# A change to a kernel

A Trainium2 kernel in raw Bass. Each change is traced through the code before it is run; then its result is given, and at the end why.

## The inputs

The reference program's inputs, by name, type and shape:

~~~text
L0_attn_x: float32 [16, 256, 128]
L0_attn_Wq: float32 [128, 128]
L0_attn_bq: float32 [128]
L0_attn_Wk: float32 [128, 32]
L0_attn_bk: float32 [32]
L0_attn_Wv: float32 [128, 32]
L0_attn_bv: float32 [32]
L0_attn_Wo: float32 [128, 128]
L0_attn_bo: float32 [128]
L0_ffn_gate_w: float32 [8, 128]
L0_ffn_experts_gate_up: float32 [8, 352, 128]
L0_ffn_experts_down: float32 [8, 128, 176]
L0_ffn_shared_gate_w: float32 [352, 128]
L0_ffn_shared_up_w: float32 [352, 128]
L0_ffn_shared_down_w: float32 [128, 352]
L0_ffn_shared_expert_gate_w: float32 [1, 128]
L1_attn_W_DQ: float32 [128, 32]
L1_attn_b_DQ: float32 [32]
L1_attn_W_UQ: float32 [32, 1024]
L1_attn_b_UQ: float32 [1024]
L1_attn_W_DKV: float32 [128, 32]
L1_attn_b_DKV: float32 [32]
L1_attn_W_UK: float32 [32, 1024]
L1_attn_b_UK: float32 [1024]
L1_attn_W_UV: float32 [32, 1024]
L1_attn_b_UV: float32 [1024]
L1_attn_W_QR: float32 [32, 256]
L1_attn_b_QR: float32 [256]
L1_attn_W_KR: float32 [128, 32]
L1_attn_b_KR: float32 [32]
L1_attn_W_O: float32 [1024, 128]
L1_attn_b_O: float32 [128]
L1_ffn_W1: float32 [128, 32]
L1_ffn_b1: float32 [32]
L1_ffn_W2: float32 [32, 8]
L1_ffn_b2: float32 [8]
L1_ffn_Wa: float32 [8, 128, 512]
L1_ffn_Wb: float32 [8, 512, 128]
~~~

## The kernel

This version passes the check below. Parts that the changes do not touch are left out, as marked.

~~~python
from collections import namedtuple
from contextlib import ExitStack
import numpy as np
import concourse.bass as bass
from concourse import mybir
F32 = mybir.dt.float32
F32R = mybir.dt.float32r
I32 = mybir.dt.int32
ALU = mybir.AluOpType
ACT = mybir.ActivationFunctionType
AX = mybir.AxisListType
P = 128
H = 128
NB, SEQ = 16, 256
NT = NB * SEQ // P
TPB = SEQ // P
# ... lines 17 to 23 left out
NH0, NKV0, HD0 = 16, 4, 8
GQ0 = NH0 // NKV0
SC0 = float(HD0) ** -0.5
# ... lines 27 to 35 left out
def wait(eng, sem, value, start=0):
    if not (isinstance(value, int) and value <= 0):
        eng.wait_ge(sem, start + value)
def by_parity(eng, step):
    step(0, 0)
    step(1, 1)
    with eng.Fori(1, NC // 2) as i:
        step(2 * i, 0)
        step(2 * i + 1, 1)
class Chain:
    def __init__(self, eng, sem, start=0):
        self.eng, self.sem, self.start, self.base, self.n = eng, sem, start, 0, 0
    def link(self, ins):
        self.n += 1
        ins.then_inc(self.sem, 1)
        self.eng.wait_ge(self.sem, self.start + self.base + self.n)
SMALL = dict(wqs=GQ0 * P, wks=P, wv=NKV0 * HD0, bqk=GQ0 + 1, bvb=NKV0 * HD0, wo=H, bo=H, masks=8, w1=RH1, b1=1, w2=E1, b2=E1,
             diag=NB, rev=E1, wdqs=P, wkap=DC1 + DR1, wckv=DC1, b1q=1, b1k=1, bckv=DC1, bo1=H, gw=GC, eps=1, ident=P, ones=P,
             pool=NB)
# ... lines 55 to 57 left out
def program(nc, a, out, stages):
    ctx = ExitStack()
    with ctx:
# ... lines 61 to 64 left out
        PS = ctx.enter_context(nc.psum_tensor("PS", [P, 8, 512], F32))
        def bank(k, n=1):
            return PS[:, k:k + n, :].rearrange("p b n -> p (b n)")
# ... lines 68 to 83 left out
        IDX = sb("IDX", [P, NB * TOP1], I32)
# ... lines 85 to 90 left out
        T = {}
        for name, n in SMALL.items():
            T[name] = small(n)
        T = names(T)
        wstage = small(2 * TPC * NG0)
        VA = small(512).rearrange("p (u k g d) -> p u k g d", u=2, k=2, g=4)
        XTB = small(512).rearrange("p (u n) -> p u n", u=2)
# ... lines 98 to 100 left out
        rev, ident, ones = T.rev, T.ident, T.ones
        block = ctx.enter_context(nc.Block())
        FFN0 = "stats_done dve_chain gate_chain rstd_in xn tr xt xhi xlo lg_pe lg_dve p_max p_exp w_all ws wt_pe wt_hi wt_lo g_pe u_pe w_pe silu prod gated h_hi h_lo down acc_copied back x_new st_new"
        FFN1 = ("stats_done dve_chain rt_chain sub rstd_in xn tr xt w_in0 w_in1 w_in2 r_pe r_act r_dve idx gelu u_pe z_pe acc_chain sum "
                "back x_half x_new st_new")
        BOTH = ("stats_done dve_chain m_chain r_chain rstd_in xn tr xt xtb kv qh qs kx v s_pe smax mm mt st_pe "
                "exp av os ot ao aot_pe aot out x_new st_new zero")
        kinds = {"f0": FFN0, "f1": FFN1, "a0": BOTH + " k_chain q qx ksz qs2",
                 "a1": BOTH + " kp_pe kp_hi kp_lo mtc raw_in prep_pe prep_copy negsel"}
        SEMS = {kind: sems(kind, which) for kind, which in kinds.items() if kind in stages}
        ST = [SEMS[kind] for kind in stages]
        tiles0, runs = MT0 * NC, {"f0": NC, "f1": NB, "a0": NB, "a1": NB}
        TOTAL = {
            "f0": dict({x: NC for x in "xn tr xt xhi xlo lg_pe lg_dve ws wt_pe wt_hi wt_lo acc_copied back x_new st_new".split()},
                       **{x: tiles0 for x in "g_pe u_pe w_pe silu prod gated h_hi h_lo down".split()},
                       stats_done=1, rstd_in=1, p_max=1, p_exp=2),
            "f1": dict({x: NC for x in "xn tr xt".split()}, **{x: NB for x in "sum back x_half x_new st_new".split()},
                       gelu=6 * NB, u_pe=6 * NB, z_pe=3 * NB, acc_chain=2 * NB, w_in0=32 * NB, w_in1=32 * NB, w_in2=32 * NB,
# ... lines 119 to 134 left out
        def norm_dve(n, hilo):
            S, D = ST[n], counts(n)
            v = nc.vector
            sem, count = x_done(n)
            v.wait_ge(sem, count)
            ch = Chain(v, S.dve_chain, D.dve_chain)
            me, mo, ve, vo = STAT[:, :, 1], STAT[:, :, 4], STAT[:, :, 2], STAT[:, :, 5]
            ch.link(v.tensor_tensor(LN[:, 0, :], me, mo, ALU.add))
            ch.link(v.tensor_tensor(LN[:, 1, :], me, mo, ALU.subtract))
            ch.link(v.scalar_tensor_tensor(LN[:, 1, :], LN[:, 1, :], H / 4.0, LN[:, 1, :], ALU.mult, ALU.mult))
            ch.link(v.tensor_tensor(LN[:, 2, :], ve, vo, ALU.add))
            v.tensor_tensor(LN[:, 2, :], LN[:, 1, :], LN[:, 2, :], ALU.add).then_inc(S.stats_done, 1)
# ... lines 147 to 150 left out
            def chunk_step(c, u):
                wait(v, S.tr, c - 1, D.tr)
                for t in range(TPC):
                    k = c * TPC + t
                    last = v.tensor_scalar(XN[:, u, t:t + 1, :], X[:, bass.ds(k, 1), :], RSTD[:, bass.ds(k, 1)],
                                           NBIAS[:, bass.ds(k, 1)], ALU.mult, ALU.add)
# ... lines 157 to 165 left out
        def norm_pe(n, hilo):
            S, D = ST[n], counts(n)
            pe = nc.tensor
            def chunk_step(c, u):
                pe.wait_ge(S.xn, D.xn + c + 1)
                wait(pe, S.xlo if hilo else S.xt, c - 1, D.xlo if hilo else D.xt)
                for t in range(TPC):
                    last = pe.transpose(bank(u)[:, t * P:(t + 1) * P], XN[:, u, t, :], ident)
                last.then_inc(S.tr, 1)
                if hilo:
                    pe.wait_ge(S.xt, D.xt + c + 1)
                    wait(pe, S.lg_dve, c - 1, D.lg_dve)
                    for t in range(TPC):
                        last = pe.matmul(bank(2 + u)[:, t * GC:(t + 1) * GC], XTC[:, u, t * P:(t + 1) * P], T.gw,
# ... lines 180 to 182 left out
        def norm_act(n, kind):
# ... lines 184 to 186 left out
            act.activation(LN[:, 3, :], LN[:, 2, :], ACT.Sqrt, scale=1.0 / H, bias=T.eps).then_inc(S.rstd_in, 1)
            def chunk_step(c, u):
                act.wait_ge(S.tr, D.tr + c + 1)
                if kind == "f0":
                    wait(act, S.lg_pe, c - 1, D.lg_pe)
                    act.activation(XTC[:, u, :], bank(u), ACT.Copy).then_inc(S.xt, 1)
                    act.activation(XHI[:, bass.ds(c * 512, 512)], bank(u), ACT.Copy).then_inc(S.xhi, 1)
                elif kind == "f1":
                    for h in range(2):
                        last = act.activation(XT[:, bass.ds((2 * c + h) * SEQ, SEQ)], bank(u)[:, h * SEQ:(h + 1) * SEQ],
                                              ACT.Copy, accum_out=POOL[:, bass.ds(2 * c + h, 1)])
                    last.then_inc(S.xt, 1)
                else:
                    act.activation(XT[:, bass.ds(c * 512, 512)], bank(u), ACT.Copy).then_inc(S.xt, 1)
            by_parity(act, chunk_step)
        POOL = T.pool
# ... lines 203 to 224 left out
        def f0_dve(n):
# ... lines 226 to 234 left out
            ch.link(v.tensor_reduce(T1, PR, AX.X, ALU.add))
# ... lines 236 to 238 left out
            for k in range(TOP0):
# ... lines 240 to 244 left out
                if k == 0:
                    ch.link(v.tensor_copy(OH, EQ))
                    ch.link(v.scalar_tensor_tensor(P2.rearrange("p t e -> p (t e)"), EQ.rearrange("p t e -> p (t e)"), -2.0,
                                                   PR.rearrange("p t e -> p (t e)"), ALU.mult, ALU.add))
                    src = P2
                else:
                    ch.link(v.tensor_tensor(OH, OH, EQ, ALU.add))
            ch.link(v.tensor_tensor(WALL[:, :, 0:E0], PR, OH, ALU.mult))
            ch.link(v.tensor_scalar(SG, SG, 1.0, None, ALU.add))
# ... lines 254 to 269 left out
            def back(c):
                v.wait_ge(S.back, D.back + c + 1)
                xs = X[:, bass.ds(c * TPC, TPC), :]
                v.tensor_tensor(xs, xs, bank(7).rearrange("p (t h) -> p t h", t=TPC), ALU.add).then_inc(S.x_new, 1)
                v.wait_ge(S.x_new, D.x_new + c + 1)
# ... lines 275 to 277 left out
            def chunk(c, first):
                for m in range(MT0):
# ... lines 280 to 289 left out
                    elif not first:
# ... lines 291 to 294 left out
            with v.Fori(1, NC) as c:
# ... lines 296 to 298 left out
        def f0_act(n):
# ... lines 300 to 306 left out
            def chunk_step(c, u):
                act.wait_ge(S.wt_pe, D.wt_pe + c + 1)
                act.activation(WTS[0:NG0, bass.ds(c * 512, 512)], bank(u)[0:NG0, :], ACT.Copy).then_inc(S.wt_hi, 1)
            by_parity(act, chunk_step)
            def high(c, m):
# ... lines 312 to 314 left out
                act.activation(HH[:, m % 2, :], GAT[:, m % 2, :], ACT.Copy).then_inc(S.h_hi, 1)
            def acc_copy(c):
                act.wait_ge(S.down, D.down + MT0 * c + MT0)
                wait(act, S.back, c, D.back)
                act.activation(ACC, bank(6), ACT.Copy, scale=0.5).then_inc(S.acc_copied, 1)
            def chunk(c, first):
                for m in range(MT0):
# ... lines 322 to 327 left out
                    elif not first:
# ... lines 329 to 332 left out
            with act.Fori(1, NC) as c:
# ... lines 334 to 336 left out
        def f0_pe(n):
# ... lines 338 to 340 left out
            def chunk_step(c, u):
# ... lines 342 to 345 left out
                for t in range(TPC):
                    last = pe.transpose(bank(u)[0:NG0, t * P:(t + 1) * P], WS[:, u, t, :], ident)
# ... lines 348 to 351 left out
            def product(out, w, m, c, sem):
# ... lines 353 to 355 left out
                last.then_inc(sem, 1)
# ... lines 357 to 374 left out
            def back(c):
                pe.wait_ge(S.acc_copied, D.acc_copied + c + 1)
                wait(pe, S.x_new, c, D.x_new)
                for t in range(TPC):
                    last = pe.transpose(bank(7)[:, t * P:(t + 1) * P], ACC[:, t * P:(t + 1) * P], ident)
                last.then_inc(S.back, 1)
            def chunk(c, first):
                for m in range(MT0):
# ... lines 383 to 385 left out
                    elif not first:
# ... lines 387 to 390 left out
            with pe.Fori(1, NC) as c:
# ... lines 392 to 395 left out
        def att(n):
# ... lines 397 to 399 left out
            B.nS = B.nh
# ... lines 401 to 405 left out
            B.MM1 = ar(5120, 32).rearrange("p (k r h) -> p k r h", k=2, r=2)
            B.KAP = ar(5376, SEQ)
# ... lines 408 to 413 left out
            B.QX = XN.rearrange("p u t h -> p (u t h)")[:, 0:1024]
            B.MH = RR[:, 0:32]
            if one:
                B.KS = XHI.rearrange("p (u h k) -> p u h k", u=2, h=8)
                B.KH = XLO[:, 0:1024]
                B.QS = XLO[:, 1024:1536].rearrange("p (u q) -> p u q", u=2)
                B.QH = XLO[:, 1536:1792]
                B.MTC = XLO[:, 1792:2048]
                B.NEG = XLO[:, 2048:3072].rearrange("p (h k) -> p h k", h=8)
            else:
                B.QS = XHI[:, 0:2048].rearrange("p (u j q) -> p u j q", u=2, j=4)
                B.KS = XHI[:, 2048:4096].rearrange("p (u g k) -> p u g k", u=2, g=4)
                B.QH = XLO[:, 0:1024]
                B.QS2 = XLO[:, 1024:2048]
# ... lines 428 to 438 stand in the diff
            g = nc.gpsimd
            sem, count = x_done(n)
            g.wait_ge(sem, count)
            if B.one:
                g.memset(B.MTC.bitcast(F32), 0.0).then_inc(S.zero, 1)
                g.wait_ge(S.zero, 1)
                g.wait_ge(S.prep_copy, 3)
                g.memset(B.KAP[DC1 + DR1:KAP, :], 1.0).then_inc(S.zero, 1)
            else:
                g.memset(B.MM, 0.0).then_inc(S.zero, 1)
            g.wait_ge(S.zero, 2 if B.one else 1)
            g.wait_ge(S.xt, NC)
            def copy(b, u):
                wait(g, S.kv if B.one else S.q, b - 1)
                g.tensor_copy(XTB[:, u, :], XT[:, bass.ds(b * SEQ, SEQ)]).then_inc(S.xtb, 1)
            copy(0, 0)
            copy(1, 1)
            with g.Fori(1, NB // 2) as i:
                copy(2 * i, 0)
                copy(2 * i + 1, 1)
        def att_pe(n):
            B = att(n)
            S = B.S
            pe = nc.tensor
            norm_pe(n, False)
            pe.wait_ge(S.xt, NC)
            if B.one:
                prep_pe(B)
                pe.wait_ge(S.negsel, 1)
# ... lines 468 to 485 stand in the diff
                    pe.matmul(bank(6)[0:DC1 + DR1, 0:SEQ], T.wkap, x, start=True, stop=True)
                    pe.matmul(bank(6)[:, SEQ:2 * SEQ], T.wdqs, x, start=True, stop=True)
# ... lines 488 to 508 stand in the diff
                last.then_inc(S.kp_pe, 1)
            def scores(b, u, m):
                if m == 0:
                    pe.wait_ge(S.qs, b + 1)
                    if B.one:
                        pe.wait_ge(S.kp_lo, 2 * b + 2)
                    else:
                        pe.wait_ge(S.ksz, b + 1)
                wait(pe, S.smax, B.nS * b + m - 1)
                if B.one:
                    k, hp = divmod(m, 4)
                    lhs, rhs = B.QS[:, u, k * P:(k + 1) * P], B.KS[:, u, 2 * hp:2 * hp + 2, :]
                else:
                    k, j, gp = m // 8, m // 2 % 4, m % 2
                    lhs, rhs = B.QS[:, u, j, k * P:(k + 1) * P], B.KS[:, u, 2 * gp:2 * gp + 2, :]
                pe.matmul(bank(m % 2), lhs, rhs, start=True, stop=True).then_inc(S.s_pe, 1)
            def scores_t(b, u, m):
                if m == 0:
                    pe.wait_ge(S.mtc if B.one else S.qs2, b + 1)
                wait(pe, S.exp, B.nS * b + m - 1)
                if B.one:
                    hp, k = divmod(m, 2)
                    for i in range(2):
                        o = bank(2 + m % 2)[:, i * SEQ:(i + 1) * SEQ]
                        pe.matmul(o, B.KS[:, u, 2 * hp + i, k * P:(k + 1) * P], B.QS[:, u, :], start=True, stop=False)
                        last = pe.matmul(o, B.NEG[:, 2 * hp + i, :], B.MTC, start=False, stop=True)
                    last.then_inc(S.st_pe, 1)
                else:
                    g, k, jp = m // 4, m // 2 % 2, m % 2
                    pe.matmul(bank(2 + m % 2), B.KS[:, u, g, k * P:(k + 1) * P], B.QS2[:, jp * 512:(jp + 1) * 512],
                              start=True, stop=True).then_inc(S.st_pe, 1)
            def values(b, u, g, more):
                pe.wait_ge(S.exp, B.nS * b + 4 * g + 4)
                if g == 0:
                    pe.wait_ge(S.v, b + (2 if more else 1))
                    pe.wait_ge(S.kx, b + (2 if more else 1))
                    if B.one and more:
                        pe.wait_ge(S.qh, b + 2)
                    wait(pe, S.x_new, b)
                    wait(pe, S.aot, b)
                for k in range(2):
                    for j in range(4):
                        if B.one:
                            pe.matmul(bank(6)[32 * j:32 * j + 32, g * SEQ:(g + 1) * SEQ], VA[:, u, k, 0, :], B.PT[:, g % 2, k, j, :],
                                      start=(k == 0), stop=(k == 1), skip_group_check=True)
                        else:
                            last = pe.matmul(bank(6, 2)[32 * j:32 * j + 32, g * SEQ:(g + 1) * SEQ], VA[:, u, k, g, :],
                                             B.PT[:, g % 2, k, j, :], start=(k == 0), stop=(k == 1), skip_group_check=True)
                if B.one:
                    for k in range(2):
                        for j in range(4):
                            last = pe.matmul(bank(7)[32 * j:32 * j + 32, g * SEQ:(g + 1) * SEQ], ones[:, 0:32],
                                             B.PT[:, g % 2, k, j, :], start=(k == 0), stop=(k == 1), skip_group_check=True)
                last.then_inc(S.av, 1)
            def turn(b, more):
                pe.wait_ge(S.os, b + 1)
                if more:
                    if B.one:
                        pe.wait_ge(S.kp_lo, 2 * b + 4)
                    else:
                        pe.wait_ge(S.qx, 2 * b + 4)
                for k in range(2):
                    for g in range(4):
                        last = pe.transpose(bank(4 + k)[:, g * P:(g + 1) * P], B.OS[:, g * SEQ + k * P:g * SEQ + (k + 1) * P], ident)
                last.then_inc(S.ot, 1)
            def turn_back(b):
                pe.wait_ge(S.ao, b + 1)
                n_ = 2 if B.one else 1
                for g in range(n_):
                    for k in range(2):
                        last = pe.transpose(bank(6)[:, g * SEQ + k * P:g * SEQ + (k + 1) * P],
                                            B.AO[:, (k * n_ + g) * P:(k * n_ + g + 1) * P], ident)
                last.then_inc(S.aot_pe, 1)
            def project_out(b):
                pe.wait_ge(S.aot, b + 1)
                for k in range(2):
                    o = bank(7)[:, k * P:(k + 1) * P]
                    if B.one:
                        for g in range(2):
                            pe.matmul(o, B.AOT[:, g * SEQ + k * P:g * SEQ + (k + 1) * P], cg[:, g * H:(g + 1) * H],
                                      start=(g == 0), stop=False)
                    else:
                        pe.matmul(o, B.AOT[:, k * P:(k + 1) * P], T.wo, start=True, stop=False)
                    last = pe.matmul(o, ones[0:1, :], (cb if B.one else T.bo)[0:1, :], start=False, stop=True)
                last.then_inc(S.out, 1)
# ... lines 594 to 616 stand in the diff
                        turn(b, more)
                    elif what == "back":
                        turn_back(b)
                    elif what == "out":
                        project_out(b)
            project(0, 0)
            if B.one:
                head_keys(0, 0)
# ... lines 625 to 630 stand in the diff
        def att_act(n):
            B = att(n)
            S = B.S
            act = nc.scalar
            norm_act(n, "a")
            if B.one:
                prep_act(B)
            def keys(b):
                act.wait_ge(S.kv, b + 1)
                if B.one:
                    wait(act, S.kp_pe, 2 * b)
                    act.activation(B.KAP[0:DC1 + DR1, :], bank(6)[0:DC1 + DR1, 0:SEQ], ACT.Identity, bias=T.b1k[0:DC1 + DR1, :])\
                        .then_inc(S.kx, 1)
                    wait(act, S.qs, b)
                    act.activation(B.QX[:, 0:SEQ], bank(6)[:, SEQ:2 * SEQ], ACT.Identity, bias=T.b1q)
                    act.activation(B.QH, bank(6)[:, SEQ:2 * SEQ], ACT.Identity, bias=T.b1q).then_inc(S.qh, 1)
                else:
                    wait(act, S.ksz, b)
                    act.activation(B.KX, bank(6)[:, 0:SEQ], ACT.Identity, bias=T.bqk[:, 4:5])
                    act.activation(B.KH, bank(6)[:, 0:SEQ], ACT.Identity, bias=T.bqk[:, 4:5]).then_inc(S.kx, 1)
            def queries(b):
                act.wait_ge(S.q, b + 1)
                wait(act, S.qs, b)
                for j in range(2):
                    last = act.activation(B.QX[:, j * SEQ:(j + 1) * SEQ], bank(4)[:, j * SEQ:(j + 1) * SEQ], ACT.Identity,
                                          bias=T.bqk[:, j:j + 1])
                last.then_inc(S.qx, 1)
                act.wait_ge(S.qx, 2 * b + 2)
                act.activation(B.QH, B.QX, ACT.Copy).then_inc(S.qh, 1)
            def head_keys(b, r):
                act.wait_ge(S.kp_pe, 2 * b + r + 1)
                wait(act, S.kp_lo, 2 * b + r)
                act.activation(B.KH, bank(4, 2), ACT.Copy).then_inc(S.kp_hi, 1)
            def exps(b, m):
                act.wait_ge(S.st_pe, B.nS * b + m + 1)
                if m % 4 == 0:
                    wait(act, S.av, B.nG * b + m // 4 - 1)
                if B.one:
                    hp, k = divmod(m, 2)
                    o = B.PT[:, hp // 2, k, hp % 2 * 2:hp % 2 * 2 + 2, :]
                else:
                    g, k, jp = m // 4, m // 2 % 2, m % 2
                    o = B.PT[:, g % 2, k, 2 * jp:2 * jp + 2, :]
                act.activation(o, bank(2 + m % 2).rearrange("p (j q) -> p j q", j=2), ACT.Exp, scale=B.scale).then_inc(S.exp, 1)
            def body(b, u, more):
# ... lines 676 to 692 stand in the diff
                act.activation(B.OS, bank(6, 2), ACT.Copy).then_inc(S.os, 1)
                act.wait_ge(S.aot_pe, b + 1)
# ... lines 695 to 706 stand in the diff
            S = B.S
            v = nc.vector
            norm_dve(n, False)
            if B.one:
                prep_dve(B)
            rchain = Chain(v, S.r_chain)
            mchain = Chain(v, S.m_chain)
            kchain = None if B.one else Chain(v, S.k_chain)
            def vals(b, u):
# ... lines 716 to 726 stand in the diff
                v.wait_ge(S.q, b + 1)
                for j in range(2, 4):
                    last = v.tensor_scalar(B.QX[:, j * SEQ:(j + 1) * SEQ], bank(5)[:, (j - 2) * SEQ:(j - 1) * SEQ],
                                           T.bqk[:, j:j + 1], None, ALU.add)
                last.then_inc(S.qx, 1)
            def stacks(b, u):
                v.wait_ge(S.qh, b + 1)
                if B.one:
                    v.scalar_tensor_tensor(B.QS[:, u, :], B.QH.bitcast(F32), T.masks[:, 6:7], B.QX[:, 0:SEQ], ALU.mult, ALU.add)\
                        .then_inc(S.qs, 1)
                    return
                v.scalar_tensor_tensor(B.QS[:, u, :, :].rearrange("p j q -> p (j q)"), B.QH.bitcast(F32), T.masks[:, 0:1], B.QX,
                                       ALU.mult, ALU.add).then_inc(S.qs, 1)
            def key_stacks(b, u):
                v.wait_ge(S.kx, b + 1)
                kchain.base, kchain.n = b, 0
                kchain.link(v.scalar_tensor_tensor(B.KSF, B.KH.bitcast(F32), T.masks[:, 1:2], B.KX, ALU.mult, ALU.add))
                for g in range(4):
                    last = v.tensor_scalar(B.KS[:, u, g, :], B.KSF, T.masks[:, 2 + g:3 + g], None, ALU.mult)
                last.then_inc(S.ksz, 1)
            def head_keys(b, u, r):
                v.wait_ge(S.kp_hi, 2 * b + r + 1)
                v.scalar_tensor_tensor(B.KS[:, u, 4 * r:4 * r + 4, :].rearrange("p h k -> p (h k)"), B.KH.bitcast(F32),
                                       T.masks[:, 7:8], bank(4, 2), ALU.mult, ALU.add).then_inc(S.kp_lo, 1)
            def smax(b, m):
                v.wait_ge(S.s_pe, B.nS * b + m + 1)
                v.tensor_reduce(B.MX[:, 2 * m:2 * m + 2], bank(m % 2).rearrange("p (h k) -> p h k", h=2), AX.X, ALU.max)\
                    .then_inc(S.smax, 1)
            def maxima(b):
                v.wait_ge(S.smax, B.nS * (b + 1))
                wait(v, S.mt, b)
                mchain.base, mchain.n = b, 0
                n_ = 2 * B.nS
                mchain.link(v.tensor_copy(B.MH[:, 0:n_], B.MX[:, 0:n_]))
                if B.one:
                    hi, lo = B.MM1[:, :, 0, :], B.MM1[:, :, 1, :]
                    mh, mx = (z[:, 0:n_].rearrange("p (k h) -> p k h", k=2) for z in (B.MH.bitcast(F32), B.MX))
                else:
                    mm = B.MM.rearrange("p (n c) -> p n c", c=32)
                    hi, lo = mm[:, :, 24], mm[:, :, 25]
                    mh, mx = B.MH.bitcast(F32), B.MX
                v.tensor_copy(hi, mh)
                v.tensor_tensor(lo, mx, mh, ALU.subtract).then_inc(S.mm, 1)
            def normalise(b):
                v.wait_ge(S.ot, b + 1)
                wait(v, S.aot_pe, b)
                rchain.base, rchain.n = b, 0
                if B.one:
                    t = bank(4, 2).rearrange("p (k x j i) -> p k x j i", k=2, x=4, j=4)
                    for k in range(2):
                        last = v.reciprocal(B.RD[:, k * 8:(k + 1) * 8], bank(4 + k)[:, 256:512].rearrange("p (x i) -> p x i", i=32)[:, :, 0])
                    rchain.link(last)
                    for k in range(2):
                        last = v.tensor_tensor(B.AO[:, k * 256:(k + 1) * 256].rearrange("p (x i) -> p x i", i=32),
                                               bank(4 + k)[:, 0:256].rearrange("p (x i) -> p x i", i=32),
                                               B.RD[:, k * 8:(k + 1) * 8].unsqueeze(2).to_broadcast([P, 8, 32]), ALU.mult)
                else:
                    for k in range(2):
                        last = v.reciprocal(B.RD[:, k * 16:(k + 1) * 16], bank(4 + k).rearrange("p (x i) -> p x i", i=32)[:, :, HD0])
                    rchain.link(last)
                    for k in range(2):
                        last = v.tensor_tensor(B.AO[:, k * P:(k + 1) * P].rearrange("p (x i) -> p x i", i=HD0),
                                               bank(4 + k).rearrange("p (x i) -> p x i", i=32)[:, :, 0:HD0],
                                               B.RD[:, k * 16:(k + 1) * 16].unsqueeze(2).to_broadcast([P, 16, HD0]), ALU.mult)
                last.then_inc(S.ao, 1)
            def add(b):
                v.wait_ge(S.out, b + 1)
                xs = X[:, bass.ds(b * TPB, TPB), :]
                v.tensor_tensor(xs, xs, bank(7)[:, 0:TPB * H].rearrange("p (t h) -> p t h", t=TPB), ALU.add).then_inc(S.x_new, 1)
                v.wait_ge(S.x_new, b + 1)
# ... lines 797 to 837 stand in the diff
            maxima(0)
            batches(v, body)
        RAW1 = ar(0, 0 + RAW1_N)
        def prep_views():
            at, out_ = 0, {}
            for name, n in RAW1_PARTS.items():
                out_[name] = RAW1[:, at:at + n]
                at += n
            return names(out_)
        def prep_pe(B):
            S = B.S
            pe = nc.tensor
            R = prep_views()
            pe.wait_ge(S.raw_in, 16)
# ... lines 852 to 864 left out
            pe.matmul(bank(3)[0:1, 0:H], ones[0:1, 0:1], T.bo1[0:1, :], start=False, stop=True).then_inc(S.prep_pe, 1)
        def prep_act(B):
# ... lines 867 to 869 left out
            act.activation(bs1[0:KAP, 0:512], bank(0)[0:KAP, :], ACT.Copy)
            act.activation(bs1[0:KAP, 512:1024], bank(1)[0:KAP, :], ACT.Copy).then_inc(S.prep_copy, 1)
            act.activation(cg, bank(2)[:, 0:2 * H], ACT.Copy).then_inc(S.prep_copy, 1)
            act.activation(cb[0:1, :], bank(3)[0:1, 0:H], ACT.Copy).then_inc(S.prep_copy, 1)
# ... lines 874 to 882 left out
        SUMT = ar(6144, SEQ)
        TH = ar(6400, NB)
# ... lines 885 to 890 left out
        DD = ar(6456, 2 * NB * TOP1).rearrange("p (a b k) -> p a b k", a=2, b=NB)
        W48 = ar(6552, NB * TOP1)
        R5, N5 = LN[:, 0, :], LN[:, 1, :]
        def f1_sp(n):
# ... lines 895 to 897 left out
            def fetch(b):
                for k in range(TOP1):
                    wait(sp, S.z_pe, TOP1 * (b - 1) + k + 1, D.z_pe)
                    e = sp.value_load(IDX[0:1, bass.ds(b * TOP1 + k, 1)], min_val=0, max_val=E1 - 1)
                    sem = (S.w_in0, S.w_in1, S.w_in2)[k]
                    sp.dma_start(WA[:, k:k + 1, :], a.zone_up.rearrange("e p n -> p e n")[:, bass.ds(e, 1), :]).then_inc(sem, 16)
                    sp.dma_start(WB[:, k:k + 1, :, :].rearrange("p s m n -> p s (m n)"),
                                 a.zone_down.rearrange("e p n -> p e n")[:, bass.ds(e, 1), :]).then_inc(sem, 16)
            fetch(0)
            with sp.Fori(1, NB) as b:
                fetch(b)
        def f1_pe(n):
# ... lines 910 to 913 left out
            pe.matmul(bank(2)[0:RH1, 0:NB], T.w1, POOL, start=True, stop=True).then_inc(S.r_pe, 1)
            pe.wait_ge(S.r_act, D.r_act + 1)
            pe.matmul(bank(2)[0:NB, 32:32 + E1], TH[0:RH1, :], T.w2[0:RH1, :], start=True, stop=True).then_inc(S.r_pe, 1)
            pe.wait_ge(S.r_dve, D.r_dve + 1)
            pe.matmul(bank(2)[:, 64:64 + 2 * NB * TOP1], ones[0:NB, :], DD[0:NB, :, :, :], start=True, stop=True).then_inc(S.r_pe, 1)
            pe.wait_ge(S.idx, D.idx + 1)
            def up(b, k):
                pe.wait_ge((S.w_in0, S.w_in1, S.w_in2)[k], D.w_in0 + 32 * (b + 1))
                wait(pe, S.gelu, 6 * b + (0, -2, 2)[k], D.gelu)
                for m in range(FT1):
                    last = pe.matmul(bank(k % 2 * 2 + m // 2)[:, m % 2 * SEQ:(m % 2 + 1) * SEQ], WA[:, k, m * P:(m + 1) * P],
                                     XT[:, bass.ds(b * SEQ, SEQ)], start=True, stop=True)
                    if m % 2:
                        last.then_inc(S.u_pe, 1)
            def down(b, k):
# ... lines 929 to 931 left out
                for m in range(FT1):
                    last = pe.matmul(bank(4 + k)[:, 0:SEQ], WB[:, k, m, :], HS[:, k, m, :], start=(m == 0), stop=(m == FT1 - 1))
                last.then_inc(S.z_pe, 1)
            def back(b):
                pe.wait_ge(S.sum, D.sum + b + 1)
                wait(pe, S.x_half, b, D.x_half)
                for t in range(TPB):
                    last = pe.transpose(bank(7)[:, t * P:(t + 1) * P], SUMT[:, t * P:(t + 1) * P], ident)
# ... lines 940 to 952 left out
            with pe.Fori(1, NB) as b:
                batch(b, False)
            down(NB - 1, 2)
            back(NB - 1)
        def f1_act(n):
# ... lines 958 to 961 left out
            act.activation(TH[0:RH1, :], bank(2)[0:RH1, 0:NB], ACT.Tanh, scale=1.0 / SEQ, bias=T.b1[0:RH1, :]).then_inc(S.r_act, 1)
            act.wait_ge(S.sub, D.sub + 1)
            act.activation(LR[0:NB, :], LR[0:NB, :], ACT.Exp).then_inc(S.r_act, 1)
# ... lines 965 to 973 left out
            with act.Fori(1, NB) as b:
                batch(b)
        def f1_dve(n):
# ... lines 977 to 980 left out
            ch.link(v.tensor_scalar(R5, RSTD, 0.5, 1.0, ALU.mult, ALU.add))
            ch.link(v.tensor_scalar(N5, NBIAS, 0.5, None, ALU.mult))
            r = slice(0, NB)
            v.wait_ge(S.r_pe, D.r_pe + 2)
            ch.link(v.tensor_tensor(LR[r], bank(2)[r, 32:32 + E1], T.b2[r], ALU.add))
# ... lines 986 to 988 left out
            ch.link(v.tensor_reduce(R1[r], LR[r], AX.X, ALU.add))
            ch.link(v.reciprocal(R2[r], R1[r]))
            ch.link(v.tensor_scalar(LR[r], LR[r], R2[r], None, ALU.mult))
            for k in range(TOP1):
# ... lines 993 to 997 left out
                if k < TOP1 - 1:
                    ch.link(v.tensor_tensor(LR[r], LR[r], EQR[r], ALU.add))
            ch.link(v.tensor_reduce(R1[r], TOPV[r], AX.X, ALU.add))
            ch.link(v.reciprocal(R2[r], R1[r]))
            ch.link(v.tensor_scalar(TOPV[r], TOPV[r], R2[r], 0.5, ALU.mult, ALU.mult))
            ch.link(v.tensor_scalar(TOPI[r], TOPI[r], -1.0, float(E1), ALU.mult, ALU.add))
            for i, x in enumerate((TOPV, TOPI)):
                last = v.tensor_tensor(DD[r, i, :, :], T.diag[r].unsqueeze(2).to_broadcast([NB, NB, TOP1]),
                                       x[r].unsqueeze(1).to_broadcast([NB, NB, TOP1]), ALU.mult)
            last.then_inc(S.r_dve, 1)
            v.wait_ge(S.r_pe, D.r_pe + 3)
            n_ = NB * TOP1
# ... lines 1010 to 1013 left out
            def batch(b):
# ... lines 1015 to 1019 left out
                ac.link(v.tensor_scalar(SUMT, bank(4)[:, 0:SEQ], w[0], None, ALU.mult))
                ac.link(v.scalar_tensor_tensor(SUMT, bank(5)[:, 0:SEQ], w[1], SUMT, ALU.mult, ALU.add))
                v.scalar_tensor_tensor(SUMT, bank(6)[:, 0:SEQ], w[2], SUMT, ALU.mult, ALU.add).then_inc(S.sum, 1)
                v.wait_ge(S.back, D.back + b + 1)
                ts = [bass.ds(b * TPB + t, 1) for t in range(TPB)]
                for t in range(TPB):
                    last = v.scalar_tensor_tensor(X[:, ts[t], :], X[:, ts[t], :], R5[:, ts[t]],
                                                  bank(7)[:, t * H:(t + 1) * H].unsqueeze(1), ALU.mult, ALU.add)
                last.then_inc(S.x_half, 1)
                v.wait_ge(S.x_half, D.x_half + b + 1)
                for t in range(TPB):
                    last = v.tensor_scalar(X[:, ts[t], :], X[:, ts[t], :], N5[:, ts[t]], None, ALU.add)
                last.then_inc(S.x_new, 1)
                v.wait_ge(S.x_new, D.x_new + b + 1)
# ... lines 1034 to 1037 left out
            with v.Fori(1, NB) as b:
# ... lines 1039 to 1042 left out
        def _(sp):
# ... lines 1044 to 1049 left out
            for n, kind in enumerate(stages):
                if kind == "f1":
                    f1_sp(n)
                if kind == "a1":
                    sem, count = x_done(n)
                    sp.wait_ge(sem, count)
# ... lines 1056 to 1058 left out
            for q in range(4):
                sp.wait_ge(L.x_new, counts(len(stages) - 1).x_new + runs[stages[-1]] // 4 * (q + 1))
# ... lines 1061 to 1063 left out
        def _(g):
            g.wait_ge(G.small_in, 16)
            g.memset(WTS[:, :].bitcast(F32), 0.0)
            g.memset(VA, 0.0).then_inc(G.zeroed, 1)
            g.wait_ge(G.zeroed, 1)
            g.memset(VA[:, :, :, :, HD0:HD0 + 1], 1.0).then_inc(G.zeroed, 1)
# ... lines 1070 to 1096 left out
        def _(v):
            v.wait_ge(G.x_in, 64)
            v.wait_ge(G.small_in, 16)
            with v.Fori(0, NC) as c:
# ... lines 1101 to 1107 left out
def layout(inputs):
# ... lines 1109 to 1115 left out
    wg = rows(np.concatenate([gu[:, :I0].reshape(-1, H), i["L0_ffn_shared_gate_w"]]), MT0 * P).T
    wu = rows(np.concatenate([gu[:, I0:].reshape(-1, H), i["L0_ffn_shared_up_w"]]), MT0 * P).T
    wd = rows(np.concatenate([dn.transpose(0, 2, 1).reshape(-1, H), i["L0_ffn_shared_down_w"].T]), MT0 * P)
# ... lines 1119 to 1126 left out
    for g in range(NKV0):
        for c in range(3):
            at = 32 * g + HD0 * c
            s["wks"][:, at:at + HD0] = wk[:, g * HD0:(g + 1) * HD0]
            s["bqk"][at:at + HD0, GQ0] = bk[g * HD0:(g + 1) * HD0]
            for j in range(GQ0):
                h = g * GQ0 + j
                s["wqs"][:, j * P + at:j * P + at + HD0] = wq[:, h * HD0:(h + 1) * HD0]
                s["bqk"][at:at + HD0, j] = bq[h * HD0:(h + 1) * HD0]
# ... lines 1136 to 1142 left out
    s["wv"][:] = i["L0_attn_Wv"]
    s["bvb"][:] = i["L0_attn_bv"]
    s["wo"][:] = i["L0_attn_Wo"].reshape(GQ0, NKV0, HD0, H).transpose(1, 0, 2, 3).reshape(P, H)
# ... lines 1146 to 1150 left out
    s["diag"][:NB] = np.eye(NB)
    s["rev"][:] = np.arange(E1, 0, -1)
    wdq, bdq = i["L1_attn_W_DQ"], i["L1_attn_b_DQ"]
    for c in range(3):
        s["wdqs"][:, c * DC1:(c + 1) * DC1] = wdq
# ... lines 1156 to 1161 left out
    s["wckv"][:] = i["L1_attn_W_DKV"]
    s["bckv"][:] = i["L1_attn_b_DKV"]
    s["bo1"][:] = i["L1_attn_b_O"]
    s["gw"][:, :E0] = i["L0_ffn_gate_w"].T
    s["gw"][:, E0] = i["L0_ffn_shared_expert_gate_w"][0]
    s["eps"][:] = EPS
    s["ident"][:] = np.eye(P)
# ... lines 1169 to 1179 left out
    for h in range(NH1):
# ... lines 1181 to 1185 left out
        r["qrp"][:DC1 + 1, h * KAP + DC1:h * KAP + DC1 + DR1] = qr[:, h, :].T
# ... lines 1187 to 1208 left out
~~~

## The check

Each version is built for the chip and then run in the instruction-level simulator with its race detector on. The run must end, and the outputs must be finite and agree with the reference within bounds. A version can fail by a data race, a semaphore race, a deadlock, NaN or inf, wrong values, a read of memory that it has not written, or a refusal by the build. The simulator fills memory that was never written with NaN and refuses most reads of bytes that still belong to an earlier tile.

## Change 1, to the kernel above

~~~diff
--- before.py
+++ after.py
@@ -428,11 +428,12 @@
                 B.KH = XLO[:, 2048:2304]
             return B
         def batches(eng, body):
-            body(0, 0, True)
-            with eng.Fori(0, (NB - 2) // 2) as i:
-                body(2 * i + 1, 1, True)
-                body(2 * i + 2, 0, True)
-            body(NB - 1, (NB - 1) % 2, False)
+            body(0, 0, 2)
+            with eng.Fori(0, NB // 2 - 2) as i:
+                body(2 * i + 1, 1, 2)
+                body(2 * i + 2, 0, 2)
+            for b in range(NB - 3, NB):
+                body(b, b % 2, min(2, NB - 1 - b))
         def att_pool(n):
             B = att(n)
             S = B.S
@@ -468,18 +469,18 @@
             pe.wait_ge(S.zero, 2 if B.one else 1)
             def maxima(b):
                 pe.wait_ge(S.mm, b + 1)
-                wait(pe, S.ao, b)
                 for k in range(2):
                     if B.one:
-                        last = pe.transpose(bank(4)[0:16, k * P:(k + 1) * P], B.MM1[:, k, :, :].rearrange("p r h -> p (r h)"), ident)
+                        last = pe.transpose(bank(0)[0:16, k * P:(k + 1) * P], B.MM1[:, k, :, :].rearrange("p r h -> p (r h)"), ident)
                         continue
                     for j in range(4):
-                        last = pe.transpose(bank(4, 2)[:, j * SEQ + k * P:j * SEQ + (k + 1) * P],
+                        last = pe.transpose(bank(0, 2)[:, j * SEQ + k * P:j * SEQ + (k + 1) * P],
                                             B.MM[:, (k * 4 + j) * P:(k * 4 + j + 1) * P], ident)
                 last.then_inc(S.mt, 1)
             def project(b, u):
                 pe.wait_ge(S.xtb, b + 1)
-                wait(pe, S.x_new, b - 1)
+                for sem in (S.kx, S.v, S.qh) if B.one else (S.kx, S.v):
+                    wait(pe, sem, b)
                 wait(pe, S.aot, b - 1)
                 x = XTB[:, u, :]
                 if B.one:
@@ -488,21 +489,21 @@
                 else:
                     pe.matmul(bank(6)[:, 0:SEQ], T.wks, x, start=True, stop=True)
                 for k in range(2):
-                    last = pe.matmul(bank(7)[:, k * 32:(k + 1) * 32], x[:, k * P:(k + 1) * P], T.wckv if B.one else T.wv,
+                    last = pe.matmul(bank(7)[:, 448 + k * 32:480 + k * 32], x[:, k * P:(k + 1) * P], T.wckv if B.one else T.wv,
                                      start=True, stop=True)
                 last.then_inc(S.kv, 1)
             def project_queries(b, u):
                 x = XTB[:, u, :]
-                wait(pe, S.qs2, b)
+                wait(pe, S.qx, 2 * b)
+                wait(pe, S.ao, b - 1)
                 for j in range(4):
                     last = pe.matmul(bank(4, 2)[:, j * SEQ:(j + 1) * SEQ], T.wqs[:, j * P:(j + 1) * P], x, start=True, stop=True)
                 last.then_inc(S.q, 1)
             def head_keys(b, r):
                 if r == 0:
                     pe.wait_ge(S.kx, b + 1)
-                    wait(pe, S.mtc, b)
-                else:
-                    pe.wait_ge(S.kp_lo, 2 * b + r)
+                    wait(pe, S.ao, b - 1)
+                wait(pe, S.kp_lo, 2 * b + r)
                 for j in range(4):
                     last = pe.matmul(bank(4, 2)[:, j * SEQ:(j + 1) * SEQ], bs1[0:KAP, (4 * r + j) * P:(4 * r + j + 1) * P],
                                      B.KAP[0:KAP, :], start=True, stop=True)
@@ -594,23 +595,23 @@
             def body(b, u, more):
                 w = 1 - u
                 maxima(b)
-                if more:
-                    project(b + 1, w)
                 if B.one:
-                    plan = ("t0 t1 keys0 t2 t3 t4 t5 v0 keys1 t6 t7 v1 s0 s1 s2 turn0 s3 s4 back0 s5 out0 s6 s7")
+                    plan = ("t0 t1 keys1 t2 t3 t4 t5 s0 v0 s1 t6 s2 t7 s3 v1 s4 s5 turn0 s6 s7 back0 out0 project0 keys0")
                 else:
-                    plan = ("t0 t1 queries0 t2 t3 t4 t5 t6 t7 v0 s0 t8 s1 t9 v1 s2 t10 s3 t11 t12 s4 t13 v2 s5 t14 s6 t15 s7 s8 "
-                            "v3 s9 s10 turn0 s11 s12 back0 s13 out0 s14 s15")
+                    plan = ("t0 t1 s0 t2 s1 t3 t4 s2 t5 s3 v0 t6 s4 t7 t8 s5 t9 s6 v1 t10 s7 t11 t12 s8 t13 s9 v2 t14 s10 t15 "
+                            "s11 v3 s12 turn0 s13 back0 out0 project0 queries0 s14 s15")
                 plan = [(x.rstrip("0123456789"), int(x.lstrip("abcdefghijklmnopqrstuvwxyz"))) for x in plan.split()]
                 for what, m in plan:
                     if what == "t":
                         scores_t(b, u, m)
                     elif what == "s" and more:
                         scores(b + 1, w, m)
-                    elif what == "keys" and more:
-                        head_keys(b + 1, m)
-                    elif what == "queries" and more:
-                        project_queries(b + 1, w)
+                    elif what == "keys" and more > 1 - m:
+                        head_keys(b + 2 - m, m)
+                    elif what == "project" and more > 1:
+                        project(b + 2, u)
+                    elif what == "queries" and more > 1:
+                        project_queries(b + 2, u)
                     elif what == "v":
                         values(b, u, m, more)
                     elif what == "turn":
@@ -625,6 +626,11 @@
                 head_keys(0, 1)
             else:
                 project_queries(0, 0)
+            project(1, 1)
+            if B.one:
+                head_keys(1, 0)
+            else:
+                project_queries(1, 1)
             for m in range(B.nS):
                 scores(0, 0, m)
             batches(pe, body)
@@ -676,17 +682,10 @@
                 if B.one:
                     act.wait_ge(S.mt, b + 1)
                     wait(act, S.st_pe, B.nS * b)
-                    act.activation(B.MTC[0:16, :], bank(4)[0:16, 0:SEQ], ACT.Copy).then_inc(S.mtc, 1)
-                if more:
-                    keys(b + 1)
+                    act.activation(B.MTC[0:16, :], bank(0)[0:16, 0:SEQ], ACT.Copy).then_inc(S.mtc, 1)
                 for m in range(B.nS):
                     exps(b, m)
-                    if m == 1 and more:
-                        if B.one:
-                            head_keys(b + 1, 0)
-                        else:
-                            queries(b + 1)
-                    if m == 5 and more and B.one:
+                    if m == 1 and more and B.one:
                         head_keys(b + 1, 1)
                 act.wait_ge(S.av, B.nG * b + B.nG)
                 wait(act, S.ot, b)
@@ -695,12 +694,23 @@
                 wait(act, S.out, b)
                 w_ = 512 if B.one else SEQ
                 act.activation(B.AOT[:, 0:w_], bank(6)[:, 0:w_], ACT.Copy).then_inc(S.aot, 1)
+                if more > 1:
+                    keys(b + 2)
+                    if B.one:
+                        head_keys(b + 2, 0)
+                    else:
+                        queries(b + 2)
             keys(0)
             if B.one:
                 head_keys(0, 0)
                 head_keys(0, 1)
             else:
                 queries(0)
+            keys(1)
+            if B.one:
+                head_keys(1, 0)
+            else:
+                queries(1)
             batches(act, body)
         def att_dve(n):
             B = att(n)
@@ -716,11 +726,11 @@
                 v.wait_ge(S.kv, b + 1)
                 wait(v, S.av, B.nG * (b - 1))
                 if B.one:
-                    v.tensor_tensor(VA[:, u, :, 0, :], bank(7)[:, 0:64].rearrange("p (k d) -> p k d", k=2),
+                    v.tensor_tensor(VA[:, u, :, 0, :], bank(7)[:, 448:512].rearrange("p (k d) -> p k d", k=2),
                                     T.bckv.unsqueeze(1).to_broadcast([P, 2, 32]), ALU.add).then_inc(S.v, 1)
                     return
                 for k in range(2):
-                    last = v.tensor_tensor(VA[:, u, k, :, 0:HD0], bank(7)[:, k * 32:(k + 1) * 32].rearrange("p (g d) -> p g d", g=4),
+                    last = v.tensor_tensor(VA[:, u, k, :, 0:HD0], bank(7)[:, 448 + k * 32:480 + k * 32].rearrange("p (g d) -> p g d", g=4),
                                            T.bvb.rearrange("p (g d) -> p g d", g=4), ALU.add)
                 last.then_inc(S.v, 1)
             def queries(b):
@@ -797,41 +807,49 @@
                 for t in range(TPB):
                     last = v.bn_stats(STAT[:, bass.ds(b * TPB + t, 1), :], X[:, bass.ds(b * TPB + t, 1), :])
                 last.then_inc(S.st_new, 1)
-            before = 3 if B.one else 11
+            before, until = (6, 8) if B.one else (11, 14)
             def body(b, u, more):
                 w = 1 - u
                 if not B.one:
                     v.wait_ge(S.mt, b + 1)
                     wait(v, S.st_pe, B.nS * b)
-                    v.tensor_tensor(B.QS2, B.QS[:, u, :, :].rearrange("p j q -> p (j q)").bitcast(F32), bank(4, 2), ALU.add)\
+                    v.tensor_tensor(B.QS2, B.QS[:, u, :, :].rearrange("p j q -> p (j q)").bitcast(F32), bank(0, 2), ALU.add)\
                         .then_inc(S.qs2, 1)
-                if more:
-                    vals(b + 1, w)
+                if more and B.one:
+                    head_keys(b + 1, w, 1)
+                for m in range(before if more else 0):
+                    smax(b + 1, m)
+                normalise(b)
+                for m in range(before, until if more else 0):
+                    smax(b + 1, m)
+                if more and B.one:
+                    maxima(b + 1)
+                add(b)
+                if more > 1:
+                    vals(b + 2, u)
                     if B.one:
-                        stacks(b + 1, w)
-                        head_keys(b + 1, w, 0)
-                        head_keys(b + 1, w, 1)
+                        stacks(b + 2, u)
+                        head_keys(b + 2, u, 0)
                     else:
-                        key_stacks(b + 1, w)
-                        queries(b + 1)
-                        stacks(b + 1, w)
-                    for m in range(before):
-                        smax(b + 1, m)
-                normalise(b)
-                if more:
-                    for m in range(before, B.nS):
+                        key_stacks(b + 2, u)
+                        queries(b + 2)
+                if more and not B.one:
+                    for m in range(until, B.nS):
                         smax(b + 1, m)
                     maxima(b + 1)
-                add(b)
-            vals(0, 0)
-            if B.one:
-                stacks(0, 0)
-                head_keys(0, 0, 0)
-                head_keys(0, 0, 1)
-            else:
-                key_stacks(0, 0)
-                queries(0)
-                stacks(0, 0)
+                    if more > 1:
+                        stacks(b + 2, u)
+            for b in range(2):
+                vals(b, b)
+                if B.one:
+                    stacks(b, b)
+                    head_keys(b, b, 0)
+                    if b == 0:
+                        head_keys(b, b, 1)
+                else:
+                    key_stacks(b, b)
+                    queries(b)
+                    stacks(b, b)
             for m in range(B.nS):
                 smax(0, m)
             v.wait_ge(S.zero, 1)
~~~

### Trace

1. The hunks in order.
- `batches`: trips and the `more` values 2, 1, 0.
- `maxima`: transposes move from bank 4 (banks 4–5 in a0) to bank 0 (banks 0–1); the `ao` wait goes.
- `project`: the `x_new` wait is replaced by `kx`, `v`, `qh`; V columns of bank 7 move from 0:64 to 448:512.
- `project_queries`, `head_keys`: new waits before writing banks 4–5.
- PE plans: projection of b+2 sits after `out0`; `keys1` serves b+1.
- PE prologue: batch 1 is projected early.
- ACT: `MTC` is read from bank 0; `keys(b+2)` goes at the end of the body.
- DVE: `vals` reads columns 448:512; the order of smax, normalise, maxima, add and stacks changes.

2. Loop trips. NB is 16, so the Fori runs i = 0..5, giving bodies 1 to 12 with u = 1, 0. The unrolled tail gives b = 13, 14, 15 with `more` 2, 1, 0. The last `project` is 15, at b = 13; `head_keys(15, 1)` comes at b = 14 because `more > 1 - m` is 1 > 0. Each batch is projected once.

3. Bank 0 for `maxima`. Could smax still be reading? `pe.wait_ge(S.mm, b + 1)` follows `v.wait_ge(S.smax, B.nS * (b + 1))`, so every score read is over. Could `s0` overwrite before `MTC` or `QS2` is formed? `t0` comes first in both plans and waits `mtc` or `qs2` at b + 1, after that read. This closes.

4. a1 keys, b = 0. The prologue leaves kp_pe at 3: (0,0), (0,1), (1,0). In body 0, `keys1` is `head_keys(1,1)` and waits kp_lo 3, supplied by the DVE prologue. ACT copies it after exps 0 and 1, DVE raises kp_lo to 4, and `s0` waits `2*1+2 = 4`. Then `project(2)`, and ACT `keys(2)` waits kp_pe 4 before rewriting `KAP`; `keys0` is `head_keys(2,0)` and waits kx 3, ao 1, kp_lo 4. At b = 7 the same numbers are kp_lo 18 for `s0`, kx 10 and ao 8. Banks 4–5 are free each time: `turn` waits kp_lo 2b+4, and `keys0` waits `ao`.

5. Deadlock in a1? DVE does smax 0..5, then `normalise` waits `ot`. PE issues `turn0` after s5; s5 needs five smax of b+1, which are available. s6 needs six, s7 needs seven, the seventh coming after `normalise`, whose `ot` precedes it. `back0` needs `ao`, `out0` needs `aot`, and `add` needs `out`. No cycle.

6. a0 likewise. DVE does smax 0..10, then `normalise`. PE's s12 needs smax 0..10, `turn0` follows, then s13 needs smax 11, which comes after `normalise`. DVE's smax 13 precedes `add`; s13 precedes `out0`. `project_queries(b+2)` needs qx 2b+4, both engines' increments for b+1, already made, and ao b+1. s14 then needs smax 0..12, and s15 needs 0..13. The chain advances. At b = 14 the `until` loop still reaches 16 because `more` is 1.

7. The two-engine count `qx`. Can one engine's increment for a later batch fill in for the other's? `queries(b+2)` on either engine needs `q` at b+3, and PE issues that projection only after `wait(pe, S.qx, 2 * b)` for its own batch. Every wait is for the full count, so no substitution arises.

8. SBUF reuse at distance two. `KS[:, u]`, `QS[:, u]` and `VA[:, u]` of batch b are rewritten for b+2. Their triggers are `kp_pe`, `kv` or `q` of b+2, all raised by PE matmuls after the last `t` of body b, and the Trainium skill says matmuls complete in program order. `VA` is also guarded by `wait(v, S.av, B.nG * (b - 1))`, which is nG*(b+1) here. ACT's writes of `QX`/`QH` wait `qs` b+2; in a0 its writes of `KX`/`KH` wait `ksz` b+2. The pool copy into `XTB[:, u]` waits kv or q at b+1, the earlier reader of that half. All ordered.

9. Bank 6 for `project(b+2)`. Its previous content is the transposed `AO`, read by ACT into `AOT`; `wait(pe, S.aot, b - 1)` becomes aot ≥ b+1. Ordered.

10. Bank 7 for `project(b+2)`. The preceding PE step, `project_out(b)`, writes bank 7 columns 0:256 and raises `out`. DVE then runs `v.tensor_tensor(xs, xs, bank(7)[:, 0:TPB * H]...)`, a read of columns 0:256 on all partitions, raising `x_new` to b+1. PE continues to `pe.matmul(bank(7)[:, 448 + k * 32:480 + k * 32], ...)` on all 128 partitions. Does anything put that write after the add?

11. The removed line `wait(pe, S.x_new, b - 1)` would have required x_new ≥ b+1 for batch b+2. The present waits are xtb b+3, kx b+2, v b+2, qh b+2 (a1) and aot b+1. The kx, v and qh counts were met in body b−1 (or the prologue). xtb needs the pool copy, which waits only for an earlier projection. aot b+1 comes from ACT before `project_out(b)` even starts. None passes through `add(b)`. The next PE wait on x_new is in `values(b+1, ..., 0)`, a body later.

12. Do disjoint columns close it? 0:256 and 448:512 share no bytes, but bank 7 is one 2 KiB bank of 512 fp32. The Trainium skill's PSUM page says a TensorE write and a VectorE read in one bank and quadrant at once raise a collision even at disjoint columns. All four quadrants are touched by both.

13. Can the two actually meet? Take a1, b = 0. After `out0`, PE runs the `wkap` and `wdqs` matmuls of 256 columns each, then the two bank 7 matmuls. DVE finishes maxima(1), waits out 1, then reads 256 columns. No semaphore separates them. In a0 DVE may be waiting at `add` when `out` arrives, with only one `wks` matmul before the bank 7 write. The same pairing recurs for b = 0..13.

14. The reverse side: `vals(b+2)` reads 448:512 after `kv`, and later bank 7 writes in `values` wait `v` at b+2. That direction is ordered. The prologue's `project(1)` has no add to meet.

15. Weighing. Loop counts, semaphores, SBUF reuse and banks 0–6 hold. The one open access is `project(b+2)` writing bank 7 while `add(b)` reads it, exposed by dropping the `x_new` wait and relying on separate columns. The forecast is an unordered PSUM bank conflict, first possible in body 0. The remaining doubt is whether the checker tests by bank or by bytes only.

Verdict before the run: it fails with a data race (chance of passing: 30 in 100).

### Result

The version failed with a data race.

~~~text
PsumBankConflict: PSUM bank conflict (core 0): DVE READ(PS) and the earlier PE WRITE(PS) both use PSUM bank 7, partitions 0-31, and nothing orders them: the earlier instruction is PE instruction #1397 and engine DVE is only synchronized with PE instructions through #1394.
Prior Instruction I-2895 :  PE Matmult out=[dt.float32@PS_set+4064:[[4096, 128], [1, 32]]] in=[dt.float32@SM_set+640:[[4352, 128], [1, 32]], dt.float32@SM_set+2427:[[4352, 128], [1, 128]]] start_tensor_calc=True stop_tensor_calc=True tile_size=(128, 128) tile_position=(0, 0)  update:S[a0_kv]++1
Current Instruction I-6738 : DVE TensorTensor wait:S[a0_out]>=1 out=[dt.float32@X_set:[[4096, 128], [1, 256]]] in=[dt.float32@X_set:[[4096, 128], [1, 256]], dt.float32@PS_set+3584:[[4096, 128], [1, 256]]] op=AluOpType.add  update:S[a0_x_new]++1
~~~

## Trying a fix

Steps 10 to 13 found it. PE #1397 is batch 2's second V matmul at PS_set+4064 (3584 + 480); DVE's a0_out>=1 wait covers only #1394, while add(0) reads PS_set+3584. project(b) must wait x_new b - 1 before writing bank 7.

~~~diff
--- before.py
+++ after.py
@@ -489,4 +489,5 @@
                 else:
                     pe.matmul(bank(6)[:, 0:SEQ], T.wks, x, start=True, stop=True)
+                wait(pe, S.x_new, b - 1)
                 for k in range(2):
                     last = pe.matmul(bank(7)[:, 448 + k * 32:480 + k * 32], x[:, k * P:(k + 1) * P], T.wckv if B.one else T.wv,
~~~

For batch b+2 the restored wait asks for x_new b+1, which add(b) raises after its bank 7 read, in both stages. The new risk is a cycle. DVE reaches add(b) needing only out b+1 and scores up to s7 in a1 or s13 in a0, all issued before project0. The prologue's values are -1 and 0, so no wait is emitted. A second conflict hidden behind this one remains possible, but banks 0 to 6 trace as ordered. Chance of passing: 88 in 100.

The patched version passed the check.

The pass confirms that ordering `project(b+2)` behind `add(b)` clears the conflict; it was not run on a chip. The patch cures the fault. It gives up overlap of `add(b)` with the V matmuls and the PE work queued behind them. By the code the move to columns 448:512 is no longer needed. The forecast's "needing only out b+1 and scores" is false: `normalise(b)` also waits `ot`, which `turn0` raises before `project0`.

## Why change 1 failed

The deciding rule is from the Trainium skill's PSUM page: a TensorE write and a VectorE read in one bank and quadrant collide even at disjoint columns. Before the change, `wait(pe, S.x_new, b - 1)` at the head of `project` kept them apart. On a chip the fault shows when the two overlap: the page reports this pairing as measured, with an error raised and mostly wrong read data.

The trace in hindsight. Steps 10 to 12 decided it: the bank 7 write, the dropped `x_new` wait and the bank rule. Step 13 names the a0 pair that the message shows.

Two counts are false. Step 5, "s5 needs five smax": `wait(pe, S.smax, B.nS * b + m - 1)` asks four for s5, five for s6 and six for s7. All six precede `normalise`, so the clearance stands, and PE does not need the seventh. Step 14, "wait `v` at b+2": the next bank 7 writes are in `values(b+1)`, which waits b+3 while batches remain; that is the count `vals(b+2)` raises.

The result settles step 15's doubt: for a PE write and a DVE read in PSUM, as here, the checker tests by bank and quadrant, not bytes. The patched version keeps the moved columns and passes once the wait is back, so the missing order was the fault.

To carry over. When a change drops a wait and moves a PSUM write to unused columns, check which other engine may still be reading or writing that bank in the same quadrants; disjoint columns do not keep a TensorE write apart from a VectorE or ScalarE access.
